# A change to a kernel

A Trainium2 kernel in raw Bass for eight cores. Each change is traced through the code before it is run; then its result is given, and at the end why.

## The inputs

From the reference program:

~~~python
kernel_name = 'mk_macaron_d1_jaxref_r8_66164c'
_drawn_inputs = setup_inputs
def setup_inputs(seed: int=0):
    np.random.seed(seed)
    _w = jnp.asarray
    def _L0_attn_setup():
        import jax, jax.numpy as jnp
        import numpy as np
        B, S, E, H, D = (1, 256, 128, 16, 64)
        LAM_INIT = 0.8
        LN_EPS = 1e-05
        key = jax.random.key(seed)
        ks = jax.random.split(key, 6)
        w = 0.02
        return {'X': jax.random.normal(ks[0], (B, S, E), dtype=jnp.float32), 'Wq': jax.random.normal(ks[1], (H, E, 2 * D), dtype=jnp.float32) * w, 'bq': jnp.zeros((H, 2 * D), dtype=jnp.float32), 'Wk': jax.random.normal(ks[2], (H, E, 2 * D), dtype=jnp.float32) * w, 'bk': jnp.zeros((H, 2 * D), dtype=jnp.float32), 'Wv': jax.random.normal(ks[3], (H, E, D), dtype=jnp.float32) * w, 'bv': jnp.zeros((H, D), dtype=jnp.float32), 'Wo': jax.random.normal(ks[4], (H * D, E), dtype=jnp.float32) * w, 'bo': jnp.zeros((E,), dtype=jnp.float32), 'gamma': jnp.ones((E,), dtype=jnp.float32), 'beta': jnp.zeros((E,), dtype=jnp.float32), 'lam': jnp.float32(0.5)}
    _L0_attn_in = _L0_attn_setup()
    def _L0_ffn_setup():
        import jax, jax.numpy as jnp
        import numpy as np
        NUM_EXPERTS = 8
        HIDDEN = 128
        FFN = 512
        BATCH = 2
        SEQ = 256
        key = jax.random.key(seed)
        k_x, k_g, k_u, k_d = jax.random.split(key, 4)
        scale_in = 1.0 / np.sqrt(HIDDEN)
        scale_mid = 1.0 / np.sqrt(FFN)
        return {'hidden_states': jax.random.normal(k_x, (BATCH, SEQ, HIDDEN), dtype=jnp.float32), 'Wg': jax.random.normal(k_g, (NUM_EXPERTS, HIDDEN, FFN), dtype=jnp.float32) * scale_in, 'Wu': jax.random.normal(k_u, (NUM_EXPERTS, HIDDEN, FFN), dtype=jnp.float32) * scale_in, 'Wd': jax.random.normal(k_d, (NUM_EXPERTS, FFN, HIDDEN), dtype=jnp.float32) * scale_mid}
    _L0_ffn_in = _L0_ffn_setup()
    _d = {'L0_attn_X': _L0_attn_in['X'], 'L0_attn_Wq': _L0_attn_in['Wq'], 'L0_attn_bq': _L0_attn_in['bq'], 'L0_attn_Wk': _L0_attn_in['Wk'], 'L0_attn_bk': _L0_attn_in['bk'], 'L0_attn_Wv': _L0_attn_in['Wv'], 'L0_attn_bv': _L0_attn_in['bv'], 'L0_attn_Wo': _L0_attn_in['Wo'], 'L0_attn_bo': _L0_attn_in['bo'], 'L0_attn_gamma': _L0_attn_in['gamma'], 'L0_attn_beta': _L0_attn_in['beta'], 'L0_attn_lam': _L0_attn_in['lam'], 'L0_ffn_Wg': _L0_ffn_in['Wg'], 'L0_ffn_Wu': _L0_ffn_in['Wu'], 'L0_ffn_Wd': _L0_ffn_in['Wd']}
    _x0 = _d['L0_attn_X']
    _d['L0_attn_X'] = jax.random.normal(jax.random.fold_in(jax.random.key(seed), 1), (8, 512, 128), dtype=_x0.dtype)
    del _x0
    return _d
def setup_inputs(seed=0):
    import zlib
    import numpy as np
    out = dict(_drawn_inputs(seed))
    spreads = {'L0_attn_bq': (0.0, 0.8),
     'L0_attn_bk': (0.0, 2.0),
     'L0_attn_bv': (0.0, 0.672),
     'L0_attn_bo': (0.0, 0.27),
     'L0_attn_gamma': (1.0, 0.577),
     'L0_attn_beta': (0.0, 0.605)}
    factors = {'L0_attn_Wq': 8.0, 'L0_attn_Wk': 8.0, 'L0_attn_Wv': 7.524}
    for name, (base, spread) in spreads.items():
        noise = np.random.default_rng([zlib.crc32(name.encode()), seed]).standard_normal(out[name].shape)
        drawn = base * np.exp(spread * noise) if base else spread * noise
        out[name] = jnp.asarray(drawn.astype(out[name].dtype))
    for name, factor in factors.items():
        out[name] = (out[name] * factor).astype(out[name].dtype)
    return out
~~~

## The kernel

This version passes the check below. Parts that the changes do not touch are left out, as marked.

~~~python
from contextlib import ExitStack
import concourse.bass as bass
from concourse import mybir
F32 = mybir.dt.float32
F32R = mybir.dt.float32r
ALU = mybir.AluOpType
ACT = mybir.ActivationFunctionType
AX_X = mybir.AxisListType.X
P = 128
CORES = 8
LN_EPS = 1e-5
FFN_SCALE = 0.5
ATTN_SCALE = 1.0 - 0.8
DMA = 16
def f32(ap):
    return ap.bitcast(F32)
def three_pass(nc, out, w_hi, w_lo, m_hi, m_lo, start, stop, low_ready=None, same_group=False):
    nc.tensor.matmul(out, w_hi, m_hi, start=start, stop=False, skip_group_check=same_group)
    nc.tensor.matmul(out, w_lo, m_hi, start=False, stop=False, skip_group_check=same_group)
    if low_ready is not None:
        nc.tensor.wait_ge(*low_ready)
    return nc.tensor.matmul(out, w_hi, m_lo, start=False, stop=stop, skip_group_check=same_group)
def wait(engine, semaphore, count):
    if count > 0:
        engine.wait_ge(semaphore, count)
class Memory:
    def __init__(self, nc, ctx):
        self.nc, self.ctx = nc, ctx
    def sb(self, name, shape, dt=F32):
        return self.ctx.enter_context(self.nc.sbuf_tensor(name, shape, dt))
    def ps(self, name, shape):
        return self.ctx.enter_context(self.nc.psum_tensor(name, shape, F32))
    def sem(self, name):
        return self.ctx.enter_context(self.nc.semaphore(name))
# ... lines 35 to 37 left out
def program(nc, m, ctx, X, Wq, bq, Wk, bk, Wv, bv, Wo, bo, gamma, beta, lam, Wg, Wu, Wd, out):
    NE, E, F = Wg.shape
    S = X.shape[1]
    J = S // P
    H, _, D2 = Wq.shape
    D = Wv.shape[2]
# ... lines 44 to 46 left out
    PAIRS = H // 2
    QT = J
    SLOTS = H * QT
# ... lines 50 to 53 left out
    KB, HB = 3, 4
    E1, E2 = 5, 4
    HALF_SLOTS = 4
    HALVES = 2
    HALF = J // HALVES
    HS = HALF * P
# ... lines 60 to 64 left out
    turn_T, y = m.sb("turn_T", [P, S]), m.sb("y", [P, J, E])
# ... lines 66 to 69 left out
    wqk_hi, wqk_lo = m.sb("wqk_hi", [P, H, 2 * P], F32R), m.sb("wqk_lo", [P, H, 2 * P], F32R)
    wv_hi, wv_lo = m.sb("wv_hi", [P, H, D], F32R), m.sb("wv_lo", [P, H, D], F32R)
    wo_hi, wo_lo = m.sb("wo_hi", [P, PAIRS, E], F32R), m.sb("wo_lo", [P, PAIRS, E], F32R)
    bq_s, bk_s, bo_s = m.sb("bq_s", [P, H]), m.sb("bk_s", [P, H]), m.sb("bo_s", [P, 1])
    bv_s = m.sb("bv_s", [P, PAIRS])
    BIAS_ROWS = 2 * H + PAIRS + 1
    bias_rows = m.sb("bias_rows", [BIAS_ROWS, P])
    raw_lam, minus_lam, one_minus_lam = m.sb("raw_lam", [P, 1]), m.sb("minus_lam", [P, 1]), m.sb("one_minus_lam", [P, 1])
    gamma_b, beta_b = m.sb("gamma_b", [P, 1, E]), m.sb("beta_b", [P, 1, E])
# ... lines 79 to 85 stand in the diff
    QK, V, O = H * 2 * P, H * D, PAIRS * E
# ... lines 87 to 93 stand in the diff
    psA = [m.ps(f"psA{i}", [P, 2, S]) for i in range(2)]
    psT, psO, psY, psM = m.ps("psT", [P, J, P]), m.ps("psO", [P, S]), m.ps("psY", [P, S]), m.ps("psM", [P, S])
    psG, psU = [psA[0][:, n] for n in range(2)], [psA[1][:, n] for n in range(2)]
    psD = psY
    psH = [psM[:, 0:HS], psO[:, 0:HS]]
    tiles = [slice(half * HALF, (half + 1) * HALF) for half in range(HALVES)]
    cols = [slice(half * HS, (half + 1) * HS) for half in range(HALVES)]
    ident_done, out_done = m.sem("ident_done"), m.sem("out_done")
    x_in = [m.sem(f"x_in{half}") for half in range(HALVES)]
    loaded = [m.sem(f"loaded{s}") for s in range(RING)]
    first_in = [[m.sem(f"first_in{u}_{k}") for k in range(3)] for u in range(RING)]
    w_hi_done, w_first, w_split, w_hi_dve = m.sem("w_hi_done"), m.sem("w_first"), m.sem("w_split"), m.sem("w_hi_dve")
    in_bias, in_rows, rows_turned = m.sem("in_bias"), m.sem("in_rows"), m.sem("rows_turned")
    a_hi_done, a_lo_done, bias_done = m.sem("a_hi_done"), m.sem("a_lo_done"), m.sem("bias_done")
    stats_done, mean_done, var_done, rstd_done = m.sem("stats_done"), m.sem("mean_done"), m.sem("var_done"), m.sem("rstd_done")
    z_done, zT_done, z_hi_done, z_lo_done = m.sem("z_done"), m.sem("zT_done"), m.sem("z_hi_done"), m.sem("z_lo_done")
    g_done, u_done, d_done = m.sem("g_done"), m.sem("u_done"), m.sem("d_done")
    gate_done, hid_done, h_hi_done, h_lo_done = m.sem("gate_done"), m.sem("hid_done"), m.sem("h_hi_done"), m.sem("h_lo_done")
    dT_copied, dT_back, x_done = m.sem("dT_copied"), m.sem("dT_back"), m.sem("x_done")
# ... lines 113 to 120 stand in the diff
        m.sem(n) for n in ("y_T_done", "y_turned", "y_scaled", "residual_done", "x2_done"))
    NORMS = [("z", 0, 0), ("z", 0, 1), ("z", 1, 0), ("z", 1, 1), ("y", 0, 0), ("y", 0, 1), ("z", 2, 0), ("z", 2, 1)]
    X_v, out_v = X[0].rearrange("(p j) e -> p j e", j=J), out[0].rearrange("(p j) e -> p j e", j=J)
    A_PIECES = [(kind, 4 * n, 4 * n + 4) for n in range(H // 4) for kind in "qk"]
    A_PIECES += [("v", 0, H // 2), ("v", H // 2, H), ("o", 0, PAIRS // 2), ("o", PAIRS // 2, PAIRS)]
    A_STEP = {FC * (2 + n // 2) + 1 + n % 2: piece for n, piece in enumerate(A_PIECES)}
    a_in = [m.sem(f"a_in{n}") for n in range(len(A_PIECES))]
# ... lines 128 to 130 left out
    def piece_of(piece):
        kind, first, end = piece
        at = slice(first, end)
# ... lines 134 to 137 left out
        cols = slice(0, P) if kind == "q" else slice(P, 2 * P)
# ... lines 139 to 145 left out
        u = NE * f + e + 1
        return (u, (0, 1, None, 2)[r]) if c < NC and r != 2 and e > 0 and u < PASSES * NE and (f, c) != (0, NC - 1) else None
    def loads(u):
        return 3 * DMA * (u // RING)
    def lo_count(u):
        return 3 * u
# ... lines 152 to 164 stand in the diff
        return m_filled, M_ORDER.index(use) + 1
    def read(use):
        if use[0] == "v":
            on = on_vector(use)
            return (v_read_dve if on else v_read_act), sum(on_vector(("v", k)) == on for k in range(use[1] + 1))
        return m_read, M_HEADS.index(use) + 1
# ... lines 171 to 225 stand in the diff
        def load_use(u):
            s = u % RING
            if u == RING:
                sp.wait_ge(w_first, 3)
            elif u > RING:
                sp.wait_ge(w_split, lo_count(u - RING))
            landed = first_in[u] if u < RING else [loaded[s]] * 3
            sp.dma_start(raw[0][:, s], Wg[u % NE]).then_inc(landed[0], DMA)
            sp.dma_start(raw[1][:, s], Wu[u % NE]).then_inc(landed[1], DMA)
            sp.dma_start(raw[2][:, s].rearrange("p (c n) -> p c n", c=FC),
                         Wd[u % NE].rearrange("(c p) n -> p c n", p=P)).then_inc(landed[2], DMA)
        def load_piece(n):
            kind, first, end = A_PIECES[n]
            at = slice(first, end)
            if kind == "v":
                sp.dma_start(raw_v[:, at], Wv[at].rearrange("h e d -> e h d")).then_inc(a_in[n], DMA)
            elif kind == "o":
                sp.dma_start(raw_o[:, at], Wo.rearrange("(g p) e -> p g e", p=P)[:, at]).then_inc(a_in[n], DMA)
            elif kind == "q":
                sp.dma_start(raw_qk[:, at, 0:P], Wq[at].rearrange("h e c -> e h c")).then_inc(a_in[n], DMA)
            else:
                sp.dma_start(raw_qk[:, at, P:2 * P], Wk[at].rearrange("h e c -> e h c")).then_inc(a_in[n], DMA)
        def load_rows():
            sp.dma_start(bias_rows[0:H], bq).then_inc(in_rows, DMA)
            sp.dma_start(bias_rows[H:2 * H], bk).then_inc(in_rows, DMA)
            sp.dma_start(bias_rows[2 * H:2 * H + PAIRS], bv.rearrange("(g n) d -> g (n d)", n=2)).then_inc(in_rows, DMA)
            sp.dma_start(bias_rows[2 * H + PAIRS:BIAS_ROWS], bo.rearrange("(a e) -> a e", a=1)).then_inc(in_rows, DMA)
        def load_biases():
            with nc.allow_non_contiguous_dma("one value for all partitions, once"):
                sp.dma_start(gamma_b[:, 0], gamma.rearrange("(a e) -> a e", a=1).to_broadcast([P, E])).then_inc(in_bias, DMA)
                sp.dma_start(beta_b[:, 0], beta.rearrange("(a e) -> a e", a=1).to_broadcast([P, E])).then_inc(in_bias, DMA)
                sp.dma_start(raw_lam[:], lam.rearrange("(a b) -> a b", a=1).to_broadcast([P, 1])).then_inc(in_bias, DMA)
        def load_x(half):
            sp.dma_start(x_a[:, tiles[half]], X_v[:, tiles[half]]).then_inc(x_in[half], DMA)
# ... lines 260 to 263 left out
        load_rows()
        for u in range(2, NE + RING):
            load_use(u)
            for n in (2 * u - 4, 2 * u - 3):
                if n < len(A_PIECES):
# ... lines 269 to 274 stand in the diff
            sp.wait_ge(x_done, HALVES + half + 1)
            sp.dma_start(out_v[:, tiles[half]], x_b[:, tiles[half]]).then_inc(out_done, DMA)
        sp.wait_ge(out_done, HALVES * DMA)
    @block.gpsimd
    def _(pool):
        def norm_scale(norm):
            n, at = NORMS.index(norm), tiles[norm[2]]
            pool.wait_ge(var_done, n + 1)
            nc.gpsimd.tensor_tensor(rstd[:, at], var_eps[:, at], minus_half[:, at], ALU.pow).then_inc(rstd_done, 1)
        def split_low(u, k):
            if u == LATE_U:
                pool.wait_ge(w_hi_dve, k + 1)
            else:
                pool.wait_ge(w_hi_done, 3 * (u if u < LATE_U else u - 1) + k + 1)
            nc.gpsimd.tensor_tensor(w_lo[k][:, u % RING], raw[k][:, u % RING], f32(w_hi[k][:, u % RING]),
                                    ALU.subtract).then_inc(w_split, 1)
        def split_attention(n, piece):
# ... lines 292 to 295 left out
            nc.gpsimd.tensor_tensor(lo, source, f32(hi), ALU.subtract).then_inc(a_lo_done, 1)
        def feed_forward(f):
            for c in range(NC):
                if (due := split_due(f, c)) is not None:
                    split_low(*due)
# ... lines 301 to 315 stand in the diff
        pool.wait_ge(ident_done, 2)
        nc.gpsimd.affine_select(out=ident[:], in_=ident[:], compare_op=ALU.not_equal, fill=1.0, base=0,
                                pattern=[[-1, P]], channel_multiplier=1).then_inc(ident_done, 1)
        pool.wait_ge(ident_done, 3)
        for norm in NORMS[0:2]:
            norm_scale(norm)
        for k in range(3):
            split_low(1, k)
# ... lines 324 to 336 stand in the diff
    @block.vector
    def _(dve):
        def norm_stats(norm, part):
            n, at = NORMS.index(norm), tiles[norm[2]]
            if norm[0:2] == ("z", 1):
                dve.wait_ge(x_done, norm[2] + 1)
            if norm[0:2] == ("z", 0):
                dve.wait_ge(x_in[norm[2]], DMA)
# ... lines 345 to 352 left out
            nc.vector.tensor_scalar(var_eps[:, at], mv[:, at, 1], LN_EPS, None, ALU.add).then_inc(var_done, 1)
        def norm_z(norm, part):
            dve.wait_ge(rstd_done, NORMS.index(norm) + 1)
# ... lines 356 to 384 left out
        def low_h(g):
            dve.wait_ge(h_hi_done, g + 1)
            nc.vector.tensor_tensor(h_lo[g % NH], hid[:, g % 2], f32(h_hi[g % NH]), ALU.subtract).then_inc(h_lo_done, 1)
        def feed_forward(f, x_from, x_to):
            for c in range(NC + 1):
# ... lines 390 to 397 left out
                if f == 0 and c - 1 in A_STEP and A_STEP[c - 1][0] == "q":
                    split_q(A_PIECES.index(A_STEP[c - 1]), A_STEP[c - 1])
            for half in range(HALVES):
                at = tiles[half]
                dve.wait_ge(dT_back, HALVES * f + half + 1)
                nc.vector.scalar_tensor_tensor(x_to[:, at], psH[half].rearrange("p (j e) -> p j e", e=E), FFN_SCALE, x_from[:, at],
                                               ALU.mult, ALU.add).then_inc(x_done, 1)
        def low_m(use, psM_=psM[:]):
            kind, k = use
# ... lines 407 to 442 stand in the diff
        def output_stats(half):
            dve.wait_ge(y_turned, half + 1)
            norm_stats(("y", 0, half), turned_y)
        def scale_output(half):
            for j in range(J)[tiles[half]]:
                last = nc.vector.scalar_tensor_tensor(y[:, j], turned_y(j), mv[:, j, 0:1], gamma_b[:, 0], ALU.subtract, ALU.mult)
            last.then_inc(y_scaled, 1)
        def output(half):
            dve.wait_ge(rstd_done, NORMS.index(("y", 0, half)) + 1)
            dve.wait_ge(y_scaled, half + 1)
            for j in range(J)[tiles[half]]:
                last = nc.vector.scalar_tensor_tensor(x_a[:, j], y[:, j], rstd[:, j:j + 1], x_a[:, j], ALU.mult, ALU.add)
            last.then_inc(x2_done, 1)
        def attention():
            for half in range(HALVES):
# ... lines 458 to 486 stand in the diff
                                           ALU.mult, ALU.add).then_inc(residual_done, 1)
            low_last_o(0)
            low_last_o(1)
            dve.wait_ge(residual_done, 1)
            output_stats(0)
# ... lines 492 to 509 left out
        for half in range(HALVES):
            norm_stats(("z", 0, half), lambda j: x_a[:, j])
        for half in range(HALVES):
# ... lines 513 to 522 left out
    def _(act):
# ... lines 524 to 546 left out
        def feed_forward(f):
# ... lines 548 to 560 left out
            for half in range(HALVES):
                nc.scalar.activation(turn_T[:, cols[half]], psD[:, cols[half]], ACT.Copy).then_inc(dT_copied, 1)
            if f == 0:
                split_high(NE, 2)
        def high_m(use, psM_=psM[:]):
            kind, k = use
            act.wait_ge(*filled(use))
# ... lines 568 to 577 stand in the diff
                act.wait_ge(*mixed(i - E2))
            for n, e in enumerate((e1[:, i % E1], e2[:, i % E2])):
                act.wait_ge(max_done, 2 * i + n + 1)
                nc.scalar.activation(e, psA[i % 2][:, n], ACT.Exp, bias=neg_max[:, i % E1, n:n + 1],
                                     accum_out=sums[:, i % E1, n:n + 1]).then_inc(exp_done, 1)
        def copy_p(i):
            h, qt = ORDER[i]
            wait(act, pv_done, (h - HB) // 2 + 1)
# ... lines 586 to 621 stand in the diff
        high_z(0, 0)
        split_high(0, 0)
        high_z(0, 1)
        split_high(0, 1)
        feed_forward(0)
        nc.scalar.activation(act_warm[:], ident[:, 0:1], ACT.Exp)
        for half in range(HALVES):
            high_z(1, half)
        attention()
        for half in range(HALVES):
# ... lines 632 to 634 left out
    def _(pe):
# ... lines 636 to 693 left out
        def turn_back(half):
            for j in range(HALF):
                last = nc.tensor.matmul(psH[half][:, j * P:(j + 1) * P], turn_T[:, half * HS + j * P:half * HS + (j + 1) * P], ident[:],
                                        start=True, stop=True, is_transpose=True)
            return last
        def fill_m(use, psM_=psM[:], low_ready=None):
            kind, k = use
            if kind == "v":
                half, st = divmod(k, J)
                at, heads = slice(st * P, (st + 1) * P), slice(half * HV, (half + 1) * HV)
                last = three_pass(nc, psM_, z_hi[:, at], z_lo[:, at], wv_hi[:, heads].rearrange("p h d -> p (h d)"),
                                  wv_lo[:, heads].rearrange("p h d -> p (h d)"), True, True)
            else:
                at = slice(0, P) if kind == "q" else slice(P, 2 * P)
                last = three_pass(nc, psM_, wqk_hi[:, k, at], wqk_lo[:, k, at], z_hi[:], z_lo[:], True, True, low_ready)
            last.then_inc(m_filled, 1)
        def score(i):
            h, qt = ORDER[i]
            at, n = slice(qt * P, (qt + 1) * P), h % KB
            if qt == 0:
                pe.wait_ge(m_hi, max(M_HEADS.index(("k", h)), M_HEADS.index(("q", h))) + 1)
            if i == 1:
                pe.wait_ge(*read(FIRST[2]))
            wait(pe, exp_done, 2 * (i - 1))
            for step, (q, k) in enumerate(((q_hi, k_hi), (q_hi, k_lo), (q_lo, k_hi))):
                if qt == 0 and step > 0:
                    pe.wait_ge(*read(("k" if step == 1 else "q", h)))
                for softmax, rows in enumerate((slice(0, D), slice(D, P))):
                    last = nc.tensor.matmul(psA[i % 2][:, softmax], q[rows, n, at], k[rows, n], start=step == 0, stop=step == 2)
                    if step == 2:
                        last.then_inc(scores, 1)
        def wait_copied(slots):
            by_vector = sum(copied_by_vector(s) for s in range(slots))
            wait(pe, copied_dve, by_vector)
            wait(pe, copied_act, slots - by_vector)
        def transpose_p(i):
# ... lines 730 to 743 stand in the diff
                last = nc.tensor.matmul(psO[head * D:(head + 1) * D], v_sb[:, kt, h], probs_kq[:, h % HB, kt],
                                        start=(kt == 0), stop=(kt == J - 1))
# ... lines 746 to 755 stand in the diff
                    h = 2 * LAST + head
                    last = nc.tensor.matmul(psH[half][head * D:(head + 1) * D], v_sb[:, kt, h], probs_kq[:, h % HB, kt, cols[half]],
                                            start=(kt == 0), stop=(kt == J - 1))
            last.then_inc(pv_done, 1)
        def project_last(half):
# ... lines 761 to 771 stand in the diff
            pe.wait_ge(z_hi_done, 2 * HALVES)
# ... lines 773 to 798 stand in the diff
        transpose_z(1)
        attention()
        transpose_z(2)
        feed_forward(1, 2)
_INS = ["L0_attn_X", "L0_attn_Wq", "L0_attn_bq", "L0_attn_Wk", "L0_attn_bk", "L0_attn_Wv", "L0_attn_bv", "L0_attn_Wo",
# ... lines 804 to 823 left out
~~~

## The check

Each version is built for the chip and then run in the instruction-level simulator with its race detector on. The run must end, and the outputs must be finite and agree with the reference within bounds. A version can fail by a data race, a semaphore race, a deadlock, NaN or inf, wrong values, a read of memory that it has not written, or a refusal by the build. The simulator fills memory that was never written with NaN and refuses most reads of bytes that still belong to an earlier tile. The race detector takes semaphore waits and drains, with what follows from them, as order. Queue order serves between TensorE's matmuls and transposes, except in the row-tile case below; on another engine it does not order a compute instruction's write after an earlier compute instruction's read, whatever the distance. It also counts as data races, when nothing orders them, two engines on one PSUM bank and 32-partition quadrant, reads included; two matmuls from different row tiles of one tiling mode into one bank and quadrant; and two Pool instructions in which different Q7 cores both read or both write the same 16 partitions, the cores being counted from each operand's start partition. A wait on an engine's compute instruction covers its earlier compute instructions. Most reads of SBUF or PSUM bytes last written under another tensor's name are refused, padding included.

## Change 1, to the kernel above

~~~diff
--- before.py
+++ after.py
@@ -79,7 +79,8 @@
     q_hi, q_lo = m.sb("q_hi", [P, KB, S], F32R), m.sb("q_lo", [P, KB, S], F32R)
     k_hi, k_lo = m.sb("k_hi", [P, KB, S], F32R), m.sb("k_lo", [P, KB, S], F32R)
     v_sb = m.sb("v_sb", [P, J, H, D])
-    neg_max, sums, recips = m.sb("neg_max", [P, E1, 2]), m.sb("sums", [P, E1, 2]), m.sb("recips", [P, E1, 2])
+    neg_max, sums = m.sb("neg_max", [P, E1, 2]), m.sb("sums", [P, E1, 2])
+    recips, ratio = m.sb("recips", [P, SLOTS, 2]), m.sb("ratio", [P, E1])
     e1, e2 = m.sb("e1", [P, E1, S]), m.sb("e2", [P, E2, S])
     room = m.sb("room", [P, HB * J * S])
     probs_kq = room[:].rearrange("p (n k q) -> p n k q", n=HB, k=J)
@@ -87,7 +88,9 @@
     raw_qk = room[:, 0:QK].rearrange("p (h c) -> p h c", h=H)
     raw_v = room[:, QK:QK + V].rearrange("p (h d) -> p h d", h=H)
     raw_o = room[:, QK + V:QK + V + O].rearrange("p (g e) -> p g e", e=E)
-    o_hi, o_lo = m.sb("o_hi", [P, S], F32R), m.sb("o_lo", [P, S], F32R)
+    o_raw, o_scale = m.sb("o_raw", [P, S]), m.sb("o_scale", [P, S])
+    scale_rows = nc.dram_tensor("scale_rows", (PAIRS, 2, S), F32, kind="Internal").ap()
+    o_hi, o_lo = ([w[:, 2 * g:2 * g + 2].rearrange("p h c -> p (h c)") for g in range(PAIRS)] for w in (wqk_hi, wqk_lo))
     gate, hid = e1[:, 0:2], e1[:, 2:4]
     held = [t[:, n] for t in (k_hi, k_lo, q_hi, q_lo) for n in range(KB)]
     h_hi, h_lo = held[0:NH], held[NH:2 * NH]
@@ -113,8 +116,8 @@
     m_filled, m_hi, m_read = m.sem("m_filled"), m.sem("m_hi"), m.sem("m_read")
     v_read_act, v_read_dve = m.sem("v_read_act"), m.sem("v_read_dve")
     scores, max_done, exp_done, recip_done = m.sem("scores"), m.sem("max_done"), m.sem("exp_done"), m.sem("recip_done")
-    e1_scaled, e2_dve, e2_pool, probs_dve, probs_pool = (
-        m.sem(n) for n in ("e1_scaled", "e2_dve", "e2_pool", "probs_dve", "probs_pool"))
+    ratio_done, rows_out, rows_in, o_raw_done = m.sem("ratio_done"), m.sem("rows_out"), m.sem("rows_in"), m.sem("o_raw_done")
+    e2_scaled, probs_dve, probs_pool = m.sem("e2_scaled"), m.sem("probs_dve"), m.sem("probs_pool")
     probs_T, copied_act, copied_dve = m.sem("probs_T"), m.sem("copied_act"), m.sem("copied_dve")
     pv_done, o_hi_done, o_lo_done, wo_done = m.sem("pv_done"), m.sem("o_hi_done"), m.sem("o_lo_done"), m.sem("wo_done")
     y_T_done, y_turned, y_scaled, residual_done, x2_done = (
@@ -152,13 +155,17 @@
     FIRST = [("k", 0), ("q", 0), ("k", 1), ("q", 1)]
     FIRST_BANK = [psT[:].rearrange("p k q -> p (k q)"), psO[:], psA[1][:, 0], psM[:]]
     HV = H // 2
-    M_AT = {2 * n + 1: ("v", n) for n in range(2 * J)}
-    for h in range(H - 2):
-        early = {H - 4: (0, 1), H - 3: (-1, 0)}.get(h, (0, 2))
-        M_AT[h * QT + early[0]] = ("k", h + 2)
-        M_AT[h * QT + early[1]] = ("q", h + 2)
-    M_ORDER = FIRST + [M_AT[i] for i in sorted(M_AT)]
-    M_HEADS = [use for use in M_ORDER if use[0] != "v"]
+    TURNS = SLOTS // 2
+    M_AT = {}
+    for h in range(H - 4):
+        M_AT[2 * h], M_AT[2 * h + 1] = ("k", h + 2), ("q", h + 2)
+    M_AT |= {2 * H - 8: ("k", H - 2), 2 * H - 7: ("q", H - 2), 2 * H - 6: ("k", H - 1), 2 * H - 5: ("q", H - 1)}
+    V_EARLY = [(("v", 0), psY), (("v", 1), psT)]
+    V_AT = {n: ("v", n + 2) for n in range(2 * J - 2)}
+    M_HEADS = FIRST + [M_AT[t] for t in sorted(M_AT)]
+    M_ORDER = FIRST + [use for use, _ in V_EARLY]
+    for t in range(TURNS):
+        M_ORDER += [at[t] for at in (M_AT, V_AT) if t in at]
     def v_of(bank):
         return bank.rearrange("p (h d) -> p h d", d=D)
     def filled(use):
@@ -171,55 +178,44 @@
     V_ON_DVE = (1, 3, 5, 7)
     def on_vector(use):
         return use[1] in V_ON_DVE
-    MIX, MIX_V, TURN, COPY, M_READ = 1, 3, 4, 5, 1
-    WEIGH = [(13, 13), (15, 13), (17, 14), (19, 14)]
-    O_HIGH, O_LOW, O_PROJECT = (20, 15), (21, 16), (22, 17)
+    TURN, COPY = 1, 2
+    WEIGH = [(6, 5), (7, 6), (8, 6), (9, 7)]
+    O_RAW, O_HIGH, O_LOW = (11, 9), (11, 9), (11, 9)
+    PROJECT = {30: 0, 31: 3}
     LAST = PAIRS - 1
     ORDER = [(h, qt) for h in range(2 * LAST) for qt in range(QT)] + [(2 * LAST + n, qt) for half in tiles for n in range(2) for qt in range(QT)[half]]
-    TURNED_LAST, COPIED_LAST = SLOTS + 1, SLOTS + 2
-    HALF_AT = (COPIED_LAST, COPIED_LAST + 1)
-    LAST_O_HIGH, LAST_PROJECT, LAST_Y, LAST_TURN = 1, 2, 3, 3
-    SPARE_T = SLOTS - HALF_SLOTS
-    ATTN_STEPS = HALF_AT[1] + LAST_TURN + 1
-    DVE_STEPS = COPIED_LAST + 1
+    HALF_ODD = SLOTS - 2 * QT
+    SPARE_T = SLOTS - HALF_SLOTS + 1
     LATE_U = NE + 1
-    LATE_STEP = {20: 0, 24: 1, 28: 2}
-    LAST_SPLIT = 10
-    def slot_due(i, lag):
-        return i - lag if 0 <= i - lag < SLOTS else None
-    def turned_at(i):
-        return [s for s in range(SLOTS) if min(s + TURN, TURNED_LAST) == i]
-    def copied_at(i):
-        return [s for s in range(SLOTS) if min(s + COPY, COPIED_LAST) == i]
-    def pair_due(i, lags):
+    LATE_TURN = {10: 0, 12: 1, 14: 2}
+    LAST_SPLIT = 5
+    def pair_due(t, lags):
         for g in range(LAST):
-            if i == 2 * QT * g + lags[g == LAST - 1]:
+            if t == QT * g + lags[g == LAST - 1]:
                 return g
         return None
     def bank_t(i):
         if i >= SPARE_T:
             n, bank = divmod(i - SPARE_T, 2)
             return psA[n][:, bank].rearrange("p (k q) -> p k q", q=P)
-        return psT[:]
-    def half_due(i, lag):
-        return HALF_AT.index(i - lag) if i - lag in HALF_AT else None
-    SCALED_V, SCALED_LESS, MIXED_V = (0, 2), (2,), (3,)
-    COPIED_V = (SLOTS - 3, SLOTS - 1)
-    def scaled_by_vector(i):
-        return i == SLOTS - 1 or i % QT in SCALED_V and i % (2 * QT) not in SCALED_LESS
+        if i % 2 == 0:
+            return psT[:]
+        return (psY if i < HALF_ODD else psM)[:].rearrange("p (k q) -> p k q", q=P)
+    MIXED_V = (5,)
+    COPIED_V = (3,)
+    def whole(i):
+        return i >= 2 * QT * LAST
+    def mixed_by_vector(i):
+        return whole(i) or i % 8 in MIXED_V
+    def scaled_by_pool(i):
+        return whole(i) or not mixed_by_vector(i)
     def copied_by_vector(i):
-        return i in COPIED_V
-    def mixed_by_vector(i):
-        return i % QT in MIXED_V
+        return not whole(i) and i % 4 in COPIED_V
     def count(which, i):
-        return sum(s % QT in which for s in range(i + 1))
-    def pool_mixed(i):
-        return i + 1 - count(MIXED_V, i)
-    def e2_scaled(i):
-        by_vector = sum(scaled_by_vector(s) for s in range(i + 1))
-        return (e2_dve, by_vector) if scaled_by_vector(i) else (e2_pool, i + 1 - by_vector)
+        return sum(which(s) for s in range(i + 1))
     def mixed(i):
-        return (probs_dve, count(MIXED_V, i)) if mixed_by_vector(i) else (probs_pool, pool_mixed(i))
+        by_vector = count(mixed_by_vector, i)
+        return (probs_dve, by_vector) if mixed_by_vector(i) else (probs_pool, i + 1 - by_vector)
     block = ctx.enter_context(nc.Block())
     @block.sync
     def _(sp):
@@ -269,6 +265,17 @@
                     load_piece(n)
             if u == 3:
                 load_biases()
+        for g in range(LAST):
+            slots = slice(2 * QT * g, 2 * QT * (g + 1))
+            sp.wait_ge(ratio_done, 2 * QT * (g + 1))
+            with nc.allow_non_contiguous_dma("one value for each row of a score tile"):
+                for n in range(2):
+                    sp.dma_start(scale_rows[g, n].rearrange("(t p) -> p t", p=P),
+                                 recips[:, 2 * QT * g + QT * n:2 * QT * g + QT * (n + 1), 0]).then_inc(rows_out, DMA)
+            sp.wait_ge(rows_out, 2 * DMA * (g + 1))
+            wait(sp, o_raw_done, g)
+            for n in range(2):
+                sp.dma_start(o_scale[n * D:(n + 1) * D], scale_rows[g, n].rearrange("(a q) -> a q", a=1).to_broadcast([D, S])).then_inc(rows_in, DMA)
         for u in range(NE + RING, PASSES * NE):
             load_use(u)
         for half in range(HALVES):
@@ -301,15 +308,15 @@
                 if f == 0 and c - 1 in A_STEP and A_STEP[c - 1][0] != "q":
                     split_attention(A_PIECES.index(A_STEP[c - 1]), A_STEP[c - 1])
         def mix(i):
-            r1, r2 = recips[:, i % E1, 0:1], recips[:, i % E1, 1:2]
-            pool.wait_ge(recip_done, i + 1)
-            if not mixed_by_vector(i):
-                nc.gpsimd.tensor_scalar(e1[:, i % E1], e1[:, i % E1], r1, 1.0, ALU.mult, ALU.mult).then_inc(e1_scaled, 1)
-            if not scaled_by_vector(i):
-                nc.gpsimd.tensor_scalar(e2[:, i % E2], e2[:, i % E2], r2, minus_lam[:], ALU.mult, ALU.mult).then_inc(e2_pool, 1)
-            if not mixed_by_vector(i):
-                pool.wait_ge(e1_scaled, pool_mixed(i))
-                pool.wait_ge(*e2_scaled(i))
+            if not scaled_by_pool(i):
+                return
+            if whole(i):
+                pool.wait_ge(recip_done, i + 1)
+                nc.gpsimd.tensor_scalar(e2[:, i % E2], e2[:, i % E2], recips[:, i, 1:2], minus_lam[:], ALU.mult, ALU.mult).then_inc(e2_scaled, 1)
+            else:
+                pool.wait_ge(ratio_done, i + 1)
+                nc.gpsimd.tensor_scalar(e2[:, i % E2], e2[:, i % E2], ratio[:, i % E1:i % E1 + 1], 1.0, ALU.mult, ALU.mult).then_inc(e2_scaled, 1)
+                pool.wait_ge(e2_scaled, count(scaled_by_pool, i))
                 nc.gpsimd.tensor_tensor(e1[:, i % E1], e1[:, i % E1], e2[:, i % E2], ALU.add).then_inc(probs_pool, 1)
         nc.gpsimd.memset(ident[:], 0.0).then_inc(ident_done, 1)
         nc.gpsimd.memset(minus_half[:], -0.5).then_inc(ident_done, 1)
@@ -324,13 +331,13 @@
         feed_forward(0)
         for norm in NORMS[2:4]:
             norm_scale(norm)
-        for i in range(SLOTS + MIX):
-            if (past := slot_due(i, MIX)) is not None:
-                mix(past)
-            if i == LAST_SPLIT:
+        for t in range(TURNS):
+            mix(2 * t)
+            mix(2 * t + 1)
+            if t == LAST_SPLIT:
                 split_low(NE, 2)
-            if i in LATE_STEP:
-                split_low(LATE_U, LATE_STEP[i])
+            if t in LATE_TURN:
+                split_low(LATE_U, LATE_TURN[t])
         for norm in NORMS[4:]:
             norm_scale(norm)
         feed_forward(1)
@@ -407,36 +414,46 @@
             dve.wait_ge(m_hi, M_HEADS.index(use) + 1)
             hi, lo, bias = (q_hi, q_lo, bq_s) if kind == "q" else (k_hi, k_lo, bk_s)
             nc.vector.scalar_tensor_tensor(lo[:, k % KB], psM_, bias[:, k:k + 1], f32(hi[:, k % KB]), ALU.add, ALU.subtract).then_inc(m_read, 1)
-        def copy_v(use):
+        def copy_v(use, bank=psO):
             half, st = divmod(use[1], J)
             dve.wait_ge(*filled(use))
-            nc.vector.tensor_copy(v_sb[:, st, half * HV:(half + 1) * HV], v_of(psM[:])).then_inc(v_read_dve, 1)
+            nc.vector.tensor_copy(v_sb[:, st, half * HV:(half + 1) * HV], v_of(bank[:].rearrange("p k q -> p (k q)") if bank is psT else bank[:])).then_inc(v_read_dve, 1)
         def maximum(i):
             for n in range(2):
                 dve.wait_ge(scores, 2 * i + n + 1)
                 nc.vector.tensor_reduce(neg_max[:, i % E1, n:n + 1], psA[i % 2][:, n], axis=AX_X, op=ALU.max, negate=True).then_inc(max_done, 1)
         def reciprocals(i):
             dve.wait_ge(exp_done, 2 * i + 2)
-            nc.vector.reciprocal(recips[:, i % E1], sums[:, i % E1]).then_inc(recip_done, 1)
-            if scaled_by_vector(i):
+            nc.vector.reciprocal(recips[:, i], sums[:, i % E1]).then_inc(recip_done, 1)
+            if not whole(i):
                 dve.wait_ge(recip_done, i + 1)
-                nc.vector.tensor_scalar(e2[:, i % E2], e2[:, i % E2], recips[:, i % E1, 1:2], minus_lam[:],
-                                        ALU.mult, ALU.mult).then_inc(e2_dve, 1)
+                nc.vector.tensor_scalar(ratio[:, i % E1:i % E1 + 1], sums[:, i % E1, 0:1], recips[:, i, 1:2], minus_lam[:],
+                                        ALU.mult, ALU.mult).then_inc(ratio_done, 1)
         def mix(i):
-            dve.wait_ge(*e2_scaled(i))
-            nc.vector.scalar_tensor_tensor(e1[:, i % E1], e1[:, i % E1], recips[:, i % E1, 0:1], e2[:, i % E2],
-                                           ALU.mult, ALU.add).then_inc(probs_dve, 1)
+            if whole(i):
+                dve.wait_ge(e2_scaled, count(scaled_by_pool, i))
+                nc.vector.scalar_tensor_tensor(e1[:, i % E1], e1[:, i % E1], recips[:, i, 0:1], e2[:, i % E2],
+                                               ALU.mult, ALU.add).then_inc(probs_dve, 1)
+            else:
+                dve.wait_ge(ratio_done, i + 1)
+                nc.vector.scalar_tensor_tensor(e1[:, i % E1], e2[:, i % E2], ratio[:, i % E1:i % E1 + 1], e1[:, i % E1],
+                                               ALU.mult, ALU.add).then_inc(probs_dve, 1)
         def copy_p(i):
             h, qt = ORDER[i]
             wait(dve, pv_done, (h - HB) // 2 + 1)
             dve.wait_ge(probs_T, i + 1)
             nc.vector.tensor_copy(probs_kq[:, h % HB, :, qt * P:(qt + 1) * P], bank_t(i)).then_inc(copied_dve, 1)
+        def raw_o(g):
+            dve.wait_ge(rows_in, 2 * DMA * (g + 1))
+            dve.wait_ge(pv_done, g + 1)
+            wait(dve, o_lo_done, g)
+            nc.vector.tensor_tensor(o_raw[:], psO[:], o_scale[:], ALU.mult).then_inc(o_raw_done, 1)
         def low_o(g):
             dve.wait_ge(o_hi_done, g + 1)
-            nc.vector.scalar_tensor_tensor(o_lo[:], psO[:], bv_s[:, g:g + 1], f32(o_hi[:]), ALU.add, ALU.subtract).then_inc(o_lo_done, 1)
+            nc.vector.scalar_tensor_tensor(o_lo[g], o_raw[:], bv_s[:, g:g + 1], f32(o_hi[g]), ALU.add, ALU.subtract).then_inc(o_lo_done, 1)
         def low_last_o(half):
             dve.wait_ge(o_hi_done, LAST + half + 1)
-            nc.vector.scalar_tensor_tensor(o_lo[:, cols[half]], psH[half], bv_s[:, LAST:LAST + 1], f32(o_hi[:, cols[half]]), ALU.add, ALU.subtract).then_inc(o_lo_done, 1)
+            nc.vector.scalar_tensor_tensor(o_lo[LAST][:, cols[half]], psH[half], bv_s[:, LAST:LAST + 1], f32(o_hi[LAST][:, cols[half]]), ALU.add, ALU.subtract).then_inc(o_lo_done, 1)
         def turned_y(j):
             half, n = divmod(j, HALF)
             return psH[half][:, n * P:(n + 1) * P]
@@ -458,29 +475,36 @@
                 low_z(1, half)
             for use, bank in zip(FIRST[:-1], FIRST_BANK):
                 low_m(use, bank)
-            for i in range(DVE_STEPS):
-                if i < SLOTS:
-                    maximum(i)
-                if i == 0:
-                    low_m(FIRST[-1], FIRST_BANK[-1])
-                if (past := slot_due(i, MIX)) is not None:
-                    reciprocals(past)
-                past = SLOTS - 1 if i == SLOTS else slot_due(i, MIX_V)
-                if past is not None and mixed_by_vector(past) and (past < SLOTS - 1 or i == SLOTS):
-                    mix(past)
-                if (g := pair_due(i, O_LOW)) is not None:
+            for t in range(TURNS + 1):
+                if t > 0:
+                    reciprocals(2 * t - 1)
+                if t < TURNS:
+                    maximum(2 * t)
+                    if t == 0:
+                        low_m(FIRST[-1], FIRST_BANK[-1])
+                    maximum(2 * t + 1)
+                    if t == 0:
+                        for use, bank in V_EARLY:
+                            if on_vector(use):
+                                copy_v(use, bank)
+                    reciprocals(2 * t)
+                if t > 0:
+                    for past in (2 * t - 2, 2 * t - 1):
+                        if mixed_by_vector(past):
+                            mix(past)
+                    if t - 1 in M_AT:
+                        low_m(M_AT[t - 1])
+                    if t - 1 in V_AT and on_vector(V_AT[t - 1]):
+                        copy_v(V_AT[t - 1])
+                if (g := pair_due(t, O_RAW)) is not None:
+                    raw_o(g)
+                for past in (2 * t - 2 * COPY, 2 * t - 2 * COPY + 1):
+                    if past >= 0 and copied_by_vector(past):
+                        copy_p(past)
+                if (g := pair_due(t, O_LOW)) is not None:
                     low_o(g)
-                if i - M_READ in M_AT:
-                    use = M_AT[i - M_READ]
-                    if use[0] != "v":
-                        low_m(use)
-                    elif on_vector(use):
-                        copy_v(use)
-                for past in copied_at(i):
-                    if copied_by_vector(past):
-                        copy_p(past)
-                if i in LATE_STEP:
-                    k = LATE_STEP[i]
+                if t in LATE_TURN:
+                    k = LATE_TURN[t]
                     dve.wait_ge(loaded[LATE_U % RING], loads(LATE_U))
                     nc.vector.tensor_copy(w_hi[k][:, LATE_U % RING], raw[k][:, LATE_U % RING]).then_inc(w_hi_dve, 1)
             nc.vector.scalar_tensor_tensor(x_a[:], beta_b[:].to_broadcast([P, J, E]), ATTN_SCALE, x_b[:],
@@ -568,10 +592,10 @@
             wait(act, scores, 2 * QT * (k - KB + 1))
             hi, bias = (q_hi, bq_s) if kind == "q" else (k_hi, bk_s)
             nc.scalar.activation(hi[:, k % KB], psM_, ACT.Identity, bias=bias[:, k:k + 1]).then_inc(m_hi, 1)
-        def copy_v(use):
+        def copy_v(use, bank=psO):
             half, st = divmod(use[1], J)
             act.wait_ge(*filled(use))
-            nc.scalar.activation(v_sb[:, st, half * HV:(half + 1) * HV], v_of(psM[:]), ACT.Copy).then_inc(v_read_act, 1)
+            nc.scalar.activation(v_sb[:, st, half * HV:(half + 1) * HV], v_of(bank[:]), ACT.Copy).then_inc(v_read_act, 1)
         def exps(i):
             wait(act, probs_T, i - E1 + 1)
             if i >= E2:
@@ -586,36 +610,41 @@
             act.wait_ge(probs_T, i + 1)
             nc.scalar.activation(probs_kq[:, h % HB, :, qt * P:(qt + 1) * P], bank_t(i), ACT.Copy).then_inc(copied_act, 1)
         def high_o(g):
-            wait(act, wo_done, g)
-            act.wait_ge(pv_done, g + 1)
-            nc.scalar.activation(o_hi[:], psO[:], ACT.Identity, bias=bv_s[:, g:g + 1]).then_inc(o_hi_done, 1)
+            act.wait_ge(o_raw_done, g + 1)
+            nc.scalar.activation(o_hi[g], o_raw[:], ACT.Identity, bias=bv_s[:, g:g + 1]).then_inc(o_hi_done, 1)
+        def high_last_o(half):
+            act.wait_ge(pv_done, LAST + half + 1)
+            nc.scalar.activation(o_hi[LAST][:, cols[half]], psH[half], ACT.Identity, bias=bv_s[:, LAST:LAST + 1]).then_inc(o_hi_done, 1)
+        def turn_y(half):
+            act.wait_ge(wo_done, LAST + half + 1)
+            nc.scalar.activation(turn_T[:, cols[half]], psY[:, cols[half]], ACT.Identity, bias=bo_s[:]).then_inc(y_T_done, 1)
         def attention():
             act.wait_ge(bias_done, 7)
             for use, bank in zip(FIRST, FIRST_BANK):
                 high_m(use, bank)
-            for i in range(ATTN_STEPS):
-                if i == COPY:
+            for t in range(TURNS + 2):
+                if t == COPY:
                     act.wait_ge(a_lo_done, len(A_PIECES))
-                for past in copied_at(i):
-                    if not copied_by_vector(past):
+                if t < TURNS:
+                    exps(2 * t)
+                    exps(2 * t + 1)
+                if t == 0:
+                    for use, bank in V_EARLY:
+                        if not on_vector(use):
+                            copy_v(use, bank)
+                for past in (2 * t - 2 * COPY, 2 * t - 2 * COPY + 1):
+                    if past >= 0 and not copied_by_vector(past):
                         copy_p(past)
-                if i - M_READ in M_AT:
-                    use = M_AT[i - M_READ]
-                    if use[0] != "v":
-                        high_m(use)
-                    elif not on_vector(use):
-                        copy_v(use)
-                if i < SLOTS:
-                    exps(i)
-                if (g := pair_due(i, O_HIGH)) is not None:
+                if t - 1 in M_AT:
+                    high_m(M_AT[t - 1])
+                if t - 1 in V_AT and not on_vector(V_AT[t - 1]):
+                    copy_v(V_AT[t - 1])
+                if (g := pair_due(t, O_HIGH)) is not None:
                     high_o(g)
-                if (half := half_due(i, LAST_O_HIGH)) is not None:
-                    act.wait_ge(wo_done, LAST)
-                    act.wait_ge(pv_done, LAST + half + 1)
-                    nc.scalar.activation(o_hi[:, cols[half]], psH[half], ACT.Identity, bias=bv_s[:, LAST:LAST + 1]).then_inc(o_hi_done, 1)
-                if (half := half_due(i, LAST_Y)) is not None:
-                    act.wait_ge(wo_done, LAST + half + 1)
-                    nc.scalar.activation(turn_T[:, cols[half]], psY[:, cols[half]], ACT.Identity, bias=bo_s[:]).then_inc(y_T_done, 1)
+            for half in range(HALVES):
+                high_last_o(half)
+            for half in range(HALVES):
+                turn_y(half)
             nc.scalar.activation(act_warm[:], ident[:, 0:1], ACT.Silu)
         act.wait_ge(ident_done, 3)
         nc.scalar.activation(act_warm[:], ident[:, 0:1], ACT.Silu)
@@ -730,14 +759,23 @@
             if i >= SPARE_T:
                 pe.wait_ge(exp_done, 2 * (SLOTS - 1 + (i - SPARE_T) // 2))
             else:
-                wait_copied(i)
+                wait_copied(i - 1)
+            if i == 0:
+                pe.wait_ge(*read(("v", 1)))
+            if i == 1:
+                pe.wait_ge(*read(("v", 0)))
+            if i == HALF_ODD + 1:
+                pe.wait_ge(*read(M_HEADS[-1]))
             pe.wait_ge(*mixed(i))
             for kt in range(J):
                 last = nc.tensor.matmul(bank_t(i)[:, kt], e1[:, i % E1, kt * P:(kt + 1) * P], ident[:], start=True, stop=True, is_transpose=True)
             last.then_inc(probs_T, 1)
         def weigh_v(g, kt):
             if kt == 0:
-                wait(pe, o_lo_done, g)
+                if g == 0:
+                    pe.wait_ge(*read(("v", 2 * J - 1)))
+                    pe.wait_ge(*read(("v", 2 * J - 2)))
+                wait(pe, o_raw_done, g)
                 wait_copied(2 * QT * (g + 1))
             for head in range(2):
                 h = 2 * g + head
@@ -746,10 +784,8 @@
             if kt == J - 1:
                 last.then_inc(pv_done, 1)
         def weigh_last(half):
-            if half == 0:
-                pe.wait_ge(*read(M_ORDER[-1]))
-            else:
-                pe.wait_ge(o_lo_done, LAST)
+            if half == 1:
+                pe.wait_ge(o_raw_done, LAST)
             wait_copied(SLOTS - 2 * QT + 2 * HALF * (half + 1))
             for kt in range(J):
                 for head in range(2):
@@ -761,11 +797,16 @@
             if half == 1:
                 pe.wait_ge(y_T_done, 1)
             pe.wait_ge(o_lo_done, LAST + half + 1)
-            three_pass(nc, psY[:, cols[half]], wo_hi[:, LAST], wo_lo[:, LAST], o_hi[:, cols[half]], o_lo[:, cols[half]],
+            three_pass(nc, psY[:, cols[half]], wo_hi[:, LAST], wo_lo[:, LAST], o_hi[LAST][:, cols[half]], o_lo[LAST][:, cols[half]],
                        False, True, same_group=half == 1).then_inc(wo_done, 1)
         def project_o(g):
+            if g == 0:
+                wait_copied(HALF_ODD)
             pe.wait_ge(o_lo_done, g + 1)
-            three_pass(nc, psY[:], wo_hi[:, g], wo_lo[:, g], o_hi[:], o_lo[:], g == 0, g == PAIRS - 1).then_inc(wo_done, 1)
+            three_pass(nc, psY[:], wo_hi[:, g], wo_lo[:, g], o_hi[g], o_lo[g], g == 0, False).then_inc(wo_done, 1)
+        def turn_y_back(half):
+            pe.wait_ge(y_T_done, half + 1)
+            turn_back(half).then_inc(y_turned, 1)
         def attention():
             pe.wait_ge(a_lo_done, len(A_PIECES))
             keep_clock(IDLE_TURNS[1][HALVES])
@@ -773,26 +814,41 @@
             for n, use in enumerate(FIRST):
                 fill_m(use, FIRST_BANK[n], (z_lo_done, 2 * HALVES) if n == 0 else None)
             score(0)
-            for i in range(ATTN_STEPS):
-                if i + 1 < SLOTS:
-                    score(i + 1)
-                for past in turned_at(i):
-                    transpose_p(past)
-                if i in M_AT:
-                    pe.wait_ge(*read(M_ORDER[M_ORDER.index(M_AT[i]) - 1]))
-                    fill_m(M_AT[i])
+            score(1)
+            for n, (use, bank) in enumerate(V_EARLY):
+                if bank is psT:
+                    pe.wait_ge(*read(FIRST[0]))
+                fill_m(use, FIRST_BANK[0] if bank is psT else bank[:])
+            for t in range(TURNS):
+                if t + 1 < TURNS:
+                    score(2 * t + 2)
+                    score(2 * t + 3)
+                if t >= TURN:
+                    transpose_p(2 * (t - TURN))
+                    transpose_p(2 * (t - TURN) + 1)
+                if t in M_AT:
+                    pe.wait_ge(*read(M_HEADS[M_HEADS.index(M_AT[t]) - 1]))
+                    fill_m(M_AT[t])
                 for kt, lag in enumerate(WEIGH):
-                    if (g := pair_due(i, lag)) is not None:
+                    if (g := pair_due(t, lag)) is not None:
                         weigh_v(g, kt)
-                if (g := pair_due(i, O_PROJECT)) is not None:
-                    project_o(g)
-                if i in HALF_AT:
-                    weigh_last(HALF_AT.index(i))
-                if (half := half_due(i, LAST_TURN)) is not None:
-                    pe.wait_ge(y_T_done, half + 1)
-                    turn_back(half).then_inc(y_turned, 1)
-                if (half := half_due(i, LAST_PROJECT)) is not None:
-                    project_last(half)
+                if t in V_AT:
+                    pe.wait_ge(*read(("v", V_AT[t][1] - 2) if V_AT[t][1] > 3 else FIRST[1]))
+                    if V_AT[t][1] > 2:
+                        pe.wait_ge(*read(("v", V_AT[t][1] - 1)))
+                    fill_m(V_AT[t], psO[:])
+                if t in PROJECT:
+                    for g in range(PROJECT[t], PROJECT.get(t + 1, LAST - 1)):
+                        project_o(g)
+            weigh_last(0)
+            transpose_p(SLOTS - 2)
+            transpose_p(SLOTS - 1)
+            project_o(LAST - 1)
+            weigh_last(1)
+            for half in range(HALVES):
+                project_last(half)
+            for half in range(HALVES):
+                turn_y_back(half)
         pe.wait_ge(ident_done, 3)
         transpose_z(0)
         feed_forward(0, 0)
~~~

### Trace

1. Hunks in order.
 - Tiles: `recips` becomes [P, SLOTS, 2]; `ratio`, `o_raw`, `o_scale` and DRAM `scale_rows` are new; `o_hi`/`o_lo` become lists of views of `wqk_hi`/`wqk_lo`.
 - Semaphores: `ratio_done`, `rows_out`, `rows_in`, `o_raw_done` and `e2_scaled` replace `e1_scaled`, `e2_dve` and `e2_pool`.
 - Schedule: loops run over `TURNS` (two slots each); `M_AT`, `V_AT`, `WEIGH`, `O_RAW`, `PROJECT`, `bank_t` and the mix/copy predicates are new.
 - SP: softmax reciprocals go through DRAM into `o_scale`.
 - Pool and DVE: mixing uses `ratio`; `raw_o` is new.
 - ACT and PE: loops by turn, early v fills in psY and psT, later v fills in psO, odd transposes in psY or psM, projections late.

2. Constants. S = 512 gives J = QT = 4; H = 16, D = 64, PAIRS = 8, LAST = 7, SLOTS = 64, TURNS = 32, HALF_ODD = 56, SPARE_T = 61. Space: `recips` goes from 40 to 512 B, `ratio` adds 20 B, and `o_raw`+`o_scale` replace the two old tiles of 2 KiB each. Growth is about half a KiB, so no sum is needed.

3. Is the arithmetic still the same function? `ratio` is sum1·recip2·(−lam), so the mix gives e1 + ratio·e2, and `raw_o` multiplies psO by `o_scale`. Slot 8g+4n+qt has `recips[..., 0]` sent to `scale_rows[g, n]` at "(t p)", which is q = 128·qt + p, then to rows n·64 to n·64+63. That matches heads 2g and 2g+1. The last pair is scaled whole, as before. It closes.

4. Does the DRAM round trip order itself? SP waits `ratio_done` ≥ 8(g+1); DVE issues each ratio after `recip_done`. The two stores reach 32(g+1), and `sp.wait_ge(rows_out, 2 * DMA * (g + 1))` takes the full count before the reading DMAs. The Trainium skill's DMA page says only the full increment means the data landed, which this wait respects. `wait(sp, o_raw_done, g)` keeps `o_scale` until the previous pair has been multiplied. It closes.

5. Are the `wqk` views free when written? `o_hi[g]` covers heads 2g and 2g+1. ACT waits `o_raw_done`, behind `pv_done` ≥ g+1, so PE has finished those heads' fills. Pool's reads of the high parts lie behind ACT's wait on `a_lo_done` at t = COPY. DVE writes `o_lo[g]` after `o_hi_done`. It closes.

6. Fill counts. PE fills 4 FIRST, v0 in psY, v1 in psT, then at each t `M_AT[t]` and `V_AT[t]`. `M_ORDER` has the same order, so `filled` agrees. v2 to v7 share psO: v2 waits `read(FIRST[1])`, and each later one waits for v(n−1). transpose 0 waits for v1 (psT), transpose 1 for v0 (psY), and 57 for the last q in psM. These close.

7. Rings. At t = 10, `exps(20)` and `exps(21)` wait `probs_T` ≥ 16 and 17, and `mixed(16)` and `mixed(17)`. `ratio[:, i % 5]` is rewritten after `exp_done` of i, which lies behind `probs_T` ≥ i−4 and therefore behind the mix of i−5. PE at t = 10 transposes 18 and 19, with copies 0..17 needed; ACT does 16 and 17 in its own t = 10 from transposes of PE's t = 9. No cycle there.

8. Late transposes: 60 uses psT and 61 uses psA[0][:, 0], waiting `exp_done` ≥ 126, which is slot 62's exps; scores 62 and 63 are issued at t = 30. 62 and 63 come after the loop. psY is first projected at t = 30 behind `wait_copied(56)`. These close.

9. Do all per-pair steps run inside their loops? `pair_due` returns g when `t == QT * g + lags[g == LAST - 1]`, so g = 0..5 use the first lag and g = 6 the second. For `WEIGH`, g = 6 gives 24+5 = 29, 30, 30, 31; PE runs t = 0..31, so all run and `pv_done` reaches 7.
 - `O_RAW` and the rest are (11, 9). g = 0 gives 11, g = 3 gives 23, g = 5 gives 31, g = 6 gives 24+9 = 33.
 - ACT: `for t in range(TURNS + 2)` is 0..33, so `high_o(6)` is issued at t = 33.
 - DVE: `for t in range(TURNS + 1)` is 0..32. t = 33 never comes, so neither `raw_o(6)` nor `low_o(6)` is issued.

10. Is there another call of `raw_o(6)` after the loop? What follows on DVE is the `x_a` update, `low_last_o(0)`, `low_last_o(1)`, then `residual_done` and `output_stats(0)`. None of them increments `o_raw_done`, whose only increment is in `raw_o`. So `o_raw_done` stops at 6.

11. Consequences. ACT at t = 33 first does copies 62 and 63, whose transposes PE must issue. PE after the loop does `weigh_last(0)`, transposes 62 and 63, then `project_o(6)`, which waits `o_lo_done` ≥ 7. `low_o` ran for g = 0..5, so that count is 6. ACT then waits in `high_o(6)` for `o_raw_done` ≥ 7. DVE waits in `low_last_o(0)` for `o_hi_done` ≥ 8, while ACT has given 6. `weigh_last(1)` would also need `o_raw_done` ≥ 7. No engine can supply any of these.

12. Could the count be meant differently, with QT or LAST not as taken? The old constants fit: old `O_LOW` for g = 6 gave 8·6+16 = 64, and the old DVE loop ran 0..66. In the new code 33 against a last t of 32 is exact, off by one turn. The omission holds.

13. Remaining places. Pool's `e2_scaled` counts 1 for each slot not mixed by the vector engine and for each whole slot; `count(scaled_by_pool, i)` agrees. Pool's add after its own scale is behind that wait. psO after `raw_o(g)` is protected by `wait(pe, o_raw_done, g)`. SP needs only `o_raw_done` ≥ 6 for its g = 6 and goes on. No race was found on the way to the stop.

14. Weighing. The one fault is certain on every schedule: pair 6's `raw_o` and `low_o` fall at turn 33, past the end of DVE's loop, while ACT and PE wait for them. Nothing traced earlier fails, so the forecast is a hang with ACT at `o_raw_done` ≥ 7, PE at `o_lo_done` ≥ 7 and DVE at `o_hi_done` ≥ 8.

Verdict before the run: it deadlocks (chance of passing: 3 in 100).

### Result

The version deadlocked.

~~~text
DeadlockException: Deadlock detected!
simulate(): machine quiescent with 24 timeline(s) still parked — deadlock:
  core 0 I-1456: parked on SemWait { wait: SyncWait { sync_type: semaphore, id: 145, ant_name: Some("scores"), wait_mode: sem_ge_imm, wait_value: Some(125), wait_reg: None }, receive_overhead_ns: 7 }
  core 0 I-157: parked on SemWait { wait: SyncWait { sync_type: semaphore, id: 152, ant_name: Some("o_raw_done"), wait_mode: sem_ge_imm, wait_value: Some(6), wait_reg: None }, receive_overhead_ns: 0 }
  core 0 I-2625: parked on SemWait { wait: SyncWait { sync_type: semaphore, id: 159, ant_name: Some("pv_done"), wait_mode: sem_ge_imm, wait_value: Some(6), wait_reg: None }, receive_overhead_ns: 4 }
  core 0 I-4534: parked on SemWait { wait: SyncWait { sync_type: semaphore, id: 152, ant_name: Some("o_raw_done"), wait_mode: sem_ge_imm, wait_value: Some(6), wait_reg: None }, receive_overhead_ns: 12 }
  core 0 I-485: parked on SemWait { wait: SyncWait { sync_type: semaphore, id: 148, ant_name: Some("recip_done"), wait_mode: sem_ge_imm, wait_value: Some(63), wait_reg: None }, receive_overhead_ns: 35 }
[cut]
~~~

## Trying a fix

The cut message shows an earlier stop than step 9's: PE waits for `o_raw_done` 6 in `weigh_v(6, 0)`. `WEIGH` puts that call at turn 24+5 = 29; `weigh_v(5, 3)`, also turn 20+9 = 29, comes later in the same `enumerate(WEIGH)` loop. `pv_done` therefore stays 5, while `raw_o(5)` needs 6. ACT's `copy_p(56)` waits for that 6. DVE waits for scores 125 in `maximum(62)`, ahead of `raw_o(5)` at turn 31; PE scores 62 at turn 30. Pool waits for `recip_done` 63, SP for `o_raw_done` 6. Pair 6 must start at turn 30 or later, after both events, and finish by 31. Behind it, step 9's slip remains: `raw_o(6)` and `low_o(6)` at turn 33 miss DVE's last turn, 32. Lag 8 supplies them.

~~~diff
--- before.py
+++ after.py
@@ -180,6 +180,6 @@
         return use[1] in V_ON_DVE
     TURN, COPY = 1, 2
-    WEIGH = [(6, 5), (7, 6), (8, 6), (9, 7)]
-    O_RAW, O_HIGH, O_LOW = (11, 9), (11, 9), (11, 9)
+    WEIGH = [(6, 6), (7, 6), (8, 7), (9, 7)]
+    O_RAW, O_HIGH, O_LOW = (11, 8), (11, 8), (11, 8)
     PROJECT = {30: 0, 31: 3}
     LAST = PAIRS - 1
~~~

Pair 6 is weighed at turns 30, 30, 31, 31, so `weigh_v(5, 3)` precedes it and scores 62 and 63 are issued before its wait. `raw_o(5)` at turn 31 then needs nothing later from PE. `pv_done` reaches 7 at turn 31; turn 32 runs `raw_o(6)`, `high_o(6)` and `low_o(6)` after `mix(62)` and `mix(63)`. No tile grows. A race or wrong value in the tail, never reached so far, is the remaining risk and looks modest. Chance of passing: 85 in 100.

The patched version passed the check.

The pass confirms that the two lag rows together end the stop. It tested neither alone, and the patched version was not run on a chip. The patch cures the fault by retiming, with no added wait; it gives up pair 6's earlier start. "Pair 6 must start at turn 30 or later" holds for the printed order of `raw_o(5)` and `maximum(62)`. For the tail, one more DVE turn would do only with further guards: the loop as printed would call `reciprocals(65)` at turn 33. The `O_HIGH` change looks optional: ACT reaches turn 33.

## Why change 1 failed

The rule is queue order: a queue cannot pass its own wait, so the step that feeds a wait may not stand behind it on the same queue. It follows from each engine having one instruction stream; here `for kt, lag in enumerate(WEIGH)` issues the new pair's kt 0 before the old pair's kt 3 within a turn. Before the change the lags (19, 14) and (13, 13) put pair 5's last slice at 59 and pair 6's first at 61.

A chip would hang too: no queue can supply the count, and the Trainium skill's page on debugging hangs lists unsatisfiable semaphore waits as a cause. Not run there.

The trace in hindsight. The forecast of a deadlock was right, but the cause of this stop was another: `weigh_v(6, 0)` at turn 29 waits ahead of both `weigh_v(5, 3)` and the scores of 62 on PE. Step 9 printed pair 6's 29 and closed with "all run and `pv_done` reaches 7", but PE stops at turn 29 and `pv_done` stays at 5. Step 10's "`o_raw_done` stops at 6": it stops at 5. Step 11's "that count is 6" and "ACT has given 6": both are 5. Step 13's SP "goes on": it is parked at `o_raw_done` ≥ 6. The turn 33 on ACT of steps 9 and 11, with `high_o(6)`, and step 11's PE steps after the loop are never reached. Step 14's "Nothing traced earlier fails", "The one fault" and its three forecast waits are false.

The turn 33 omission of steps 9 and 12 is real in the code, but this run does not reach it. The patched version lacks it: lag 8 in `O_RAW` and `O_LOW` gives turn 32, the last of DVE's loop.

To carry over. When lags are retimed with a shorter tail for the last group, list for each turn the steps of neighbouring groups in issue order, and check that no wait stands ahead of a step on the same queue that feeds it, directly or through other engines' steps; also check the last turn against every engine's loop bound.
